# Two graph layers, neighbour-max gather then masked attention, over eight batches

A Trainium2 kernel in raw Bass, and a series of changes to it. Each change is traced through the code, then its result is given.

The kernel runs rounds over eight batches of 16 tiles of 128 rows, and the attention over a batch is worked off in two sweeps during the next round, with the last batch's in `last_batch`. GpSimd gathers neighbour rows from a DRAM table by indices that the DVE finds, the DVE takes the maximum over them, and the PE transposes and multiplies the rows into `ps_l`, from which ACT saves `h_acc` and `s1_acc`. For attention, ACT turns `edge` tiles into a blocking term, DVE and ACT build exponentials of leaky scores, and the DVE writes rows scaled by the reciprocal sums into `hz` for the PE. The SP queue loads and stores tiles, edges and parked halves of the exponentials. Each engine has its own instruction stream, and counting semaphores such as `S["s_copied"]`, `S["h_saved"]`, `S["blocked_ready"]` and `S["av_done"]` order them, with `order` ordering DVE operations among themselves.

## The inputs

The reference program's inputs, by name, type and shape:

~~~text
x: float32 [8, 2048, 256]
adj: int32 [8, 2048, 2048]
L0_gnn_W: float32 [512, 256]
L0_gnn_b: float32 [256]
L1_gnn_W: float32 [256, 256]
L1_gnn_a: float32 [512, 1]
~~~

## The kernel

This version passes the check below. Parts that the changes do not touch are left out, as marked.

~~~python
from contextlib import ExitStack
import concourse.bass as bass
from concourse import mybir
fp32 = mybir.dt.float32
bf16 = mybir.dt.bfloat16
i32 = mybir.dt.int32
u8 = mybir.dt.uint8
ALU = mybir.AluOpType
ACT = mybir.ActivationFunctionType
AX = mybir.AxisListType
P = 128
NB, N, C = 8, 2048, 256
TILES = N // P
HALF = N // 2
KEEP = 25
ROWS = N + 1
WORD = 8
WORDS = N // WORD
CHUNKS = (13, 12)
PAIRS = TILES // 2
N_FIRST = 6
EPS = 1e-5
EXP_AND_LN = 6
SLOPE = 0.4
BLOCKED = 1e30
PIECE = 512
C_ID, C_IOTA = 0, P
C_PACK = C_IOTA + WORD
C_ONE = C_PACK + 16
C_KEY = C_ONE + P
C_COLS = C_KEY + WORDS
# ... lines 32 to 34 left out
    def mark(self, instruction):
        instruction.then_inc(self.sem, 1)
        self.n += 1
        return self.n
def graph_layers(nc, x, adj, W0, b0, W1, a1, const_f, const_i, out):
    ctx = ExitStack()
    with ctx:
        def sb(name, shape, dt):
            return ctx.enter_context(nc.sbuf_tensor(name, shape, dt))
        def ps(name, shape, dt):
            return ctx.enter_context(nc.psum_tensor(name, shape, dt))
        def sem(name):
            return ctx.enter_context(nc.semaphore(name))
        table = [nc.dram_tensor(f"h_table{u}", (ROWS, C), fp32).ap() for u in range(2)]
        edges_t = nc.dram_tensor("edges_t", (NB * N, N), u8).ap()
        p_rest = nc.dram_tensor("p_rest", (TILES, P, HALF), fp32).ap()
        x1_dram = nc.dram_tensor("x1_rows", (NB * N, C), fp32).ap()
# ... lines 52 to 122 left out
        S = {n: sem(n) for n in (
# ... lines 124 to 145 left out
        LAST = NB * TILES - 1
        last_out0 = ps_n[:, 0:C]
        EARLY = N - P
        SLOTS = 8
        def blocked_of(j):
            return nbt if j % 4 == 0 else gb[0][:, j % 4 * 4 - 4:j % 4 * 4, :].rearrange("p k c -> p (k c)").bitcast(bf16)
        def p_of(j):
            if j % 4 >= 2:
                return lk[j % 2]
            return stage[:, :, :].rearrange("p m n -> p (m n)").bitcast(fp32)[:, j % 2 * N:(j % 2 + 1) * N]
# ... lines 156 to 175 left out
        def _(sp):
# ... lines 177 to 185 left out
            def load_l(tb, b, t, u):
                sp.dma_start(xl[u][:, :], x_rows[bass.ds(b * N + t * P, P), :]).then_inc(l_in[u], 16)
                sp.dma_start(hl[u][:, 0, :], table[tb][t * P:(t + 1) * P, :]).then_inc(l_in[u], 16)
            def load_edge(bt_, t, u):
                sp.dma_start(edge[u][:, :, :], edges_t[bass.ds(bt_ * N + (t % 8) * 2 * P, 2 * P), :]
                             .rearrange("(k p) n -> p k n", p=P)).then_inc(edge_in[u], 16)
# ... lines 192 to 201 left out
            sp.dma_start(val[0][:, 0:2 * C], a1.rearrange("f a -> a f").to_broadcast([P, 2 * C])).then_inc(S["weights_in"], 16)
            sp.sem_inc(S["edges_stored"], 16)
            sp.wait_ge(S["ones_ready"], 1)
            for tb in range(2):
# ... lines 206 to 214 left out
            def store_edges(b, q):
                g4 = b * 4 + q
                sp.wait_ge(S["edges_ready"], (g4 * 4 + 4) * 2)
                sp.wait_ge(S["edges_stored"], g4 * 16 + 16)
                at = 4 * P * (q % 2)
                sp.dma_start(edges_t.rearrange("(b m p) n -> b p m n", p=P, m=TILES)[bass.ds(b, 1)]
                             .rearrange("b p m n -> p (b m) n")[:, :, q * 4 * P:(q + 1) * 4 * P],
                             stage[:, :, at:at + 4 * P]).then_inc(S["edges_stored"], 16)
            store_edges(0, 0)
            def store_p(i, jj):
                sp.wait_ge(S["exp_ready"], firsts(i) + 1)
                sp.wait_ge(p_in[jj], seconds(i) // 2 * 16)
                sp.dma_start(p_rest[i % 32], lk[jj][:, HALF:N]).then_inc(p_stored[jj], 16)
            def load_p(i, jj):
                sp.wait_ge(p_stored[jj], (seconds(i) // 2 + 1) * 16)
                sp.wait_ge(S["av_done"], i)
                sp.dma_start(lk[jj][:, 0:HALF], p_rest[i % 32 - 16]).then_inc(p_in[jj], 16)
            def step(b, tb, t, n, a, l, e, w, last, new, old):
                v = b * TILES + t
                u = t % 2
                it = (b - 1) * 32 + t * 2
                sweep, before = t // 8 % 2, (t - 1) // 8 % 2
                if old and before:
                    load_p(it - 1, 1)
                    if last and t == 15:
                        load_p(it, 0)
                if n:
                    m = (b + 1) * PAIRS + t - N_FIRST
                    sp.wait_ge(hn_stored[u], (b + 1) * 64 + (t - N_FIRST) // 2 * 16)
                    load_xn(m, xn[u][:, :, :], xn_in[u])
                if e:
                    nt = (t + 1) % 16
                    eb = b - 1 + (t + 1) // 16
                    if t == 15:
                        sp.wait_ge(S["edges_stored"], 16 * 4 * eb + 16 * 5)
                    if w:
                        sp.wait_ge(S["blocked_ready"], (b - 1) * 16 + min(2 * t, 16))
                    load_edge(eb, nt, nt % 2)
                    if last and t == 15:
                        load_edge(eb, 1, 1)
                if l and not (b == NB - 1 and t == 15):
                    sp.wait_ge(S["cat_transposed"], v)
                    sp.wait_ge(S["stats_ready"], PAIRS + v)
                    if t == 15:
                        for k in range(2):
                            sp.wait_ge(hn_stored[k], b * 64 + 128)
                        load_l(1 - tb, b + 1, 0, 0)
                    else:
                        load_l(tb, b, t + 1, (t + 1) % 2)
                if old and not before and l:
                    store_p(it - 2, 0)
                if new and sweep:
                    load_p(it + 1, 1) if last and t == 15 else load_p(it, 0)
                if a:
                    sp.wait_ge(S["signed"], v + 5)
                    load_adj(v + 6, u)
                if l:
                    sp.wait_ge(S["stats_ready"], PAIRS + v + 1)
                    sp.dma_start(x1_dram[bass.ds(v * P, P), :], x1[u][:, :]).then_inc(x1_stored[u], 16)
                if old and not before and l:
                    store_p(it - 1, 1)
                if n:
# ... lines 277 to 279 left out
                    store_hn(1 - tb, t - N_FIRST, m, u, xn[u][:, :, :])
                if t % 4 == 3 and l and not (last and t == 15):
                    store_edges(b + (t + 1) // 16, (t + 1) // 4 % 4)
            def load_xo(bt_, h, f):
                sp.wait_ge(S["res_ready"], f)
                for u in range(2):
                    sp.wait_ge(x1_stored[u], bt_ * 128 + 128)
                sp.dma_start(xo[:, :, :], x1_dram[bass.ds(bt_ * N + h * HALF, HALF), :]
                             .rearrange("(k p) c -> p k c", p=P)).then_inc(S["xo_in"], 16)
            def store_out(bt_, h, f):
                sp.wait_ge(S["res_ready"], f + 1)
                sp.dma_start(out_rows[bass.ds(bt_ * N + h * HALF, HALF), :].rearrange("(k p) c -> p k c", p=P),
                             go[:, :, :]).then_inc(S["out_stored"], 16)
            def round_(b, tb, first=False, last=False):
                for t in range(TILES):
                    step(b, tb, t, n=0 <= t - N_FIRST < PAIRS and not last, a=not (last and t >= 10),
                         l=True, e=t == 15 or (not first and t < 7),
                         w=not first and not (b == 1 and t == 0), last=last, new=not first,
                         old=not first and not (b == 1 and t == 0))
                    if not first:
                        if t == 1 and not (b == 1):
                            store_out(b - 2, 1, b * 2 - 3)
                        if t == 4:
                            load_xo(b - 1, 0, b * 2 - 2)
                        if t == 9:
                            store_out(b - 1, 0, b * 2 - 2)
                        if t == 12:
                            load_xo(b - 1, 1, b * 2 - 1)
            round_(0, 0, first=True)
            round_(1, 1)
            for b in range(2, NB - 1):
                round_(b, b % 2)
            round_(NB - 1, 1, last=True)
            def last_batch():
                for t in range(2, PAIRS):
                    sp.wait_ge(S["blocked_ready"], (NB - 1) * TILES + 2 * t - 2)
                    load_edge(NB - 1, t, t % 2)
                    if t == 3:
                        store_out(NB - 2, 1, 2 * NB - 3)
# ... lines 319 to 322 left out
                for q in range(4):
                    sp.wait_ge(bank_added, 2 * q + 2)
                    rows = (NB - 1) * N + q * 4 * P
                    src = go[:, 4 * q:4 * q + 4, :] if q < 2 else go_last[:, 4 * q - 8:4 * q - 4, :]
                    sp.dma_start(out_rows[rows:rows + 4 * P, :].rearrange("(k p) c -> p k c", p=P), src
                                 ).then_inc(S["out_stored"], 16)
# ... lines 329 to 331 left out
        def _(pool):
            nc.gpsimd.memset(zeros[:, :], 0.0).then_inc(S["zeros_ready"], 1)
            pool.wait_ge(S["zrow_stored"], 32)
            for b in range(NB):
# ... lines 336 to 338 left out
                for t in range(TILES):
                    g, u, k = b * TILES + t, t % 2, 0
                    pool.wait_ge(S["idx_ready"], g + 1)
                    for c, n in enumerate(CHUNKS):
                        pool.wait_ge(maxed[c], g + 1)
                        for s in range(n):
                            if g == LAST and c == 1 and s >= SLOTS:
                                pool.wait_ge(S["signed"], NB * TILES)
                                pool.indirect_dma_start(go_last[:, s - SLOTS, :], None, table[tb],
# ... lines 348 to 356 left out
        def _(act):
            def sign(k, a, u):
                act.wait_ge(adj_in[u], k * 16 + 16)
                act.wait_ge(S["words_done"], a)
                nc.scalar.activation(sg[:, :], ad[u][:, :], ACT.Sign).then_inc(S["signed"], 1)
            def evacuate_signs(a, col, half):
                tiles = slice(half * PAIRS, (half + 1) * PAIRS)
                act.wait_ge(S["signs_transposed"], 2 * a + half + 1)
                nc.scalar.activation(bits[:, tiles, :], sgt.rearrange("p (m n) -> p m n", n=P), ACT.Square
                                     ).then_inc(S["bits_ready"], 1)
                act.wait_ge(S["edges_stored"], a // 4 * 16)
                nc.scalar.activation(stage[:, tiles, col:col + P], sgt.rearrange("p (m n) -> p m n", n=P), ACT.Relu
                                     ).then_inc(S["edges_ready"], 1)
            def scale_words(a):
                act.wait_ge(S["words_done"], a + 1)
                nc.scalar.activation(wb[:, :], words, ACT.Identity, scale=float(1 << 20)).then_inc(S["words_scaled"], 1)
            def root(q, u, cols):
                act.wait_ge(S["stats_ready"], q + 1)
                nc.scalar.activation(lnv[u][:, cols], mv[u][:, cols, 1], ACT.Ln, bias=EPS).then_inc(S["ln_ready"], 1)
                act.wait_ge(S["ln_ready"], q + 1)
                nc.scalar.activation(rs0[u][:, cols], lnv[u][:, cols], ACT.Exp, scale=-0.5).then_inc(S["rs0_ready"], 1)
            def norm_pair(q, u, rows):
                act.wait_ge(S["norm_ready"], q + 1)
                for k in range(2):
                    ins = nc.scalar.activation(rows[:, k, :], rows[:, k, :], ACT.Relu,
                                               bias=nmr[u][:, k:k + 1], scale=rs[u][:, k:k + 1])
                ins.then_inc(S["hn_ready"], 1)
            def first_norms():
                act.wait_ge(S["stats_ready"], PAIRS)
                nc.scalar.activation(ln_first[:, :], mv_first[:, :, 1], ACT.Ln, bias=EPS).then_inc(S["ln_ready"], PAIRS)
                act.wait_ge(S["ln_ready"], PAIRS)
                nc.scalar.activation(rs0_first[:, :], ln_first[:, :], ACT.Exp, scale=-0.5).then_inc(S["rs0_ready"], PAIRS)
                act.wait_ge(S["norm_ready"], PAIRS)
                for m in range(PAIRS):
                    for k in range(2):
                        row = first_rows(m)[:, k, :]
                        ins = nc.scalar.activation(row, row, ACT.Relu, bias=nmr_first[:, 2 * m + k:2 * m + k + 1],
                                                   scale=rs_first[:, 2 * m + k:2 * m + k + 1])
                    ins.then_inc(S["hn_ready"], 1)
            def load_tables():
                act.add_instruction(mybir.InstLoadActFuncSet(
                    name=nc.get_next_instruction_name(), engine=mybir.EngineType.Activation,
                    act_func_set_id=EXP_AND_LN, ins=[], outs=[]))
            def first_masks(a):
                sign(a // 2, a, a % 2)
                evacuate_signs(a, a * P, 0)
                evacuate_signs(a, a * P, 1)
                scale_words(a)
            load_tables()
            first_masks(0)
            first_norms()
            for a in range(1, 4):
                first_masks(a)
            def blocked(i, k, jj, u):
                act.wait_ge(edge_in[u], k * 16 + 16)
                act.wait_ge(S["val_ready"], firsts(i))
                nc.scalar.activation(nbt[:, :], edge[u][:, jj, :], ACT.Identity, scale=BLOCKED, bias=-BLOCKED
                                     ).then_inc(S["blocked_ready"], 1)
            def relu_part(i, j, jj):
                act.wait_ge(S["val_ready"], firsts(i) + 1)
                act.wait_ge(S["av_done"], i)
                act.wait_ge(p_stored[jj], firsts(i) // 2 * 16)
# ... lines 419 to 431 left out
            def step(b, i, u, t, n, a, l, new, old, fl):
                v = b * TILES + i * 2 + u
                k = b * PAIRS + i
                it = (b - 1) * 32 + i * 4 + u * 2
                sweep, before = t // 8 % 2, (t - 1) // 8 % 2
                j = i * 4 + u * 2 - 16 * sweep
                j1 = j - 1 if t % 8 else 15
                j2 = j - 2 if t % 8 else 14
                start, rest = new and not sweep, old and not before
                if start:
                    blocked(it, (b - 1) * 4 + i, 0, u)
                if rest:
                    exp_part(it - 2, j2, 0)
                    relu_part(it - 1, j1, 1)
                if v == LAST:
                    act.wait_ge(half_transposed, 1)
                    nc.scalar.copy(hcat[:, 0:2, :], ps_t[:, 0:C].rearrange("p (k n) -> p k n", n=P)).then_inc(half_copied, 1)
                    act.wait_ge(maxed[0], LAST + 2)
                    for j in range(4):
                        last_blocked(j)
                    act.wait_ge(S["edges_stored"], 16 + 16 * 4 * NB)
                    act.wait_ge(S["s_copied"], NB)
                    for j in range(2):
                        act.wait_ge(val_early, j + 1)
# ... lines 456 to 469 left out
                if l:
                    root(PAIRS + v, u, slice(0 if n else 2, 3))
                if a:
                    evacuate_signs(v + 4, (v + 4) % 8 * P, 0)
                if l:
                    act.wait_ge(S["norm_ready"], PAIRS + v + 1)
                    nc.scalar.activation(y1[:, :], x1[u][:, :], ACT.Relu, bias=nmr[u][:, 2:3], scale=rs[u][:, 2:3]
                                         ).then_inc(S["y1_ready"], 1)
                if a:
                    evacuate_signs(v + 4, (v + 4) % 8 * P, 1)
                if rest:
                    exp_part(it - 1, j1, 1)
                if l:
                    act.wait_ge(S["y1_transposed"], v + 1)
                    nc.scalar.copy(h1t[:, :, :], ps_t[:, 0:C].rearrange("p (k n) -> p k n", n=P)
                                   ).then_inc(S["h1t_ready"], 1)
                if start:
                    if not t:
                        act.wait_ge(S["s_copied"], b)
                    relu_part(it, j, 0)
                if t == 0 and new:
# ... lines 491 to 493 left out
                if l:
                    act.wait_ge(S["h_done"], v + 1)
                    if not (b == 0):
                        act.wait_ge(S["s_copied"], b)
                        act.wait_ge(S["h_copied"], b)
                    nc.scalar.copy(h_acc[:, bass.ds(i * 2 + u, 1), :].rearrange("p a c -> p (a c)"), ps_l[:, 0:C + 1])
                    nc.scalar.copy(s1_acc[:, bass.ds((i * 2 + u) * P, P)], ps_l[:, 384:384 + P]).then_inc(S["h_saved"], 1)
                if a:
                    scale_words(v + 4)
                if n:
                    norm_pair(PAIRS + v, u, xn[u])
            def round_(b, first=False, last=False):
                def pair(i, t0):
                    for u in range(2):
                        t = t0 + u
                        one = b == 1
                        fl = {1: b * 2 - 3, 9: b * 2 - 2}.get(t) if not first and not (one and t == 1) else None
                        step(b, i, u, t, n=0 <= t - N_FIRST < PAIRS and not last, a=not (last and t >= 12),
                             l=True, new=not first, old=not first and not (one and t == 0), fl=fl)
                for i in range(PAIRS):
                    pair(i, 2 * i)
            def last_blocked(j):
                act.wait_ge(edge_in[j // 2 % 2], ((NB - 1) * 4 + j // 4) * 16 + 16)
                act.wait_ge(S["val_ready"], (NB - 1) * TILES + max(j - 3, 0))
                nc.scalar.activation(blocked_of(j)[:, :], edge[j // 2 % 2][:, j % 2, :], ACT.Identity, scale=BLOCKED,
                                     bias=-BLOCKED).then_inc(S["blocked_ready"], 1)
            def last_relu(j):
                act.wait_ge(S["val_ready"], (NB - 1) * TILES + j + 1)
                act.wait_ge(S["s_copied"], NB + (j >= 2))
                act.wait_ge(S["av_done"], (NB - 1) * 32 + max(j - 2, 1))
                e = EARLY if j < 2 else 0
                nc.scalar.activation(p_of(j)[:, e:N], val[j % 2][:, e:N], ACT.Relu, scale=1 - SLOPE, bias=s2p[:, j:j + 1]
                                     ).then_inc(S["relu_ready"], 1)
            def last_exp(j):
                act.wait_ge(S["leaky_ready"], (NB - 1) * TILES + j + 1)
                nc.scalar.activation(p_of(j)[:, :], p_of(j)[:, :], ACT.Exp, bias=nb[:, j:j + 1], accum_out=za[:, j:j + 1]
                                     ).then_inc(S["exp_ready"], 1)
            def last_batch():
                last_relu(0)
                last_relu(1)
                last_exp(0)
# ... lines 535 to 545 left out
                for q in range(8):
                    act.wait_ge(bank_done, q + 1)
                    dst = go[:, 2 * q:2 * q + 2, :] if q < 4 else go_last[:, 2 * q - 8:2 * q - 6, :]
                    nc.scalar.activation(dst, last_bank(q).rearrange("p (k c) -> p k c", c=C), ACT.Gelu
                                         ).then_inc(bank_gelu, 1)
            round_(0, first=True)
            round_(1)
            for b in range(2, NB - 1):
                round_(b)
            round_(NB - 1, last=True)
            last_batch()
        @block.vector
        def _(dve):
            order = S["order"]
            V = nc.vector
# ... lines 561 to 586 left out
            def normaliser(o, q, u, cols):
                mean, var = mv[u][:, cols, 0], mv[u][:, cols, 1]
                dve.wait_ge(S["rs0_ready"], q + 1)
                dve.wait_ge(order, o.n)
                n = o.mark(V.tensor_tensor(lt[:, 0, cols], rs0[u][:, cols], rs0[u][:, cols], ALU.mult))
                dve.wait_ge(order, n)
                n = o.mark(V.scalar_tensor_tensor(out=lt[:, 1, cols], in0=var, scalar=EPS, in1=lt[:, 0, cols],
                                                  op0=ALU.add, op1=ALU.mult))
                dve.wait_ge(order, n)
                n = o.mark(V.tensor_scalar(lt[:, 0, cols], lt[:, 1, cols], -0.5, 1.5, ALU.mult, ALU.add))
                dve.wait_ge(order, n)
                n = o.mark(V.tensor_tensor(rs[u][:, cols], rs0[u][:, cols], lt[:, 0, cols], ALU.mult))
                dve.wait_ge(order, n)
                V.scalar_tensor_tensor(out=nmr[u][:, cols], in0=mean, scalar=-1.0, in1=rs[u][:, cols],
                                       op0=ALU.mult, op1=ALU.mult).then_inc(S["norm_ready"], 1)
# ... lines 602 to 604 left out
            def search(o, a, u, find_words, find_nodes):
                nodes = cand[:, :, :].rearrange("p k w -> p (k w)")
                work = cand2[:, :, :].rearrange("p k w -> p (k w)")
                nw = nn = o.n
                if find_words:
                    dve.wait_ge(S["words_read"], a + 1)
                if find_nodes:
                    dve.wait_ge(order, nn)
                    nn = o.mark(V.tensor_tensor(cand2[:, :, :], hi[:, :].unsqueeze(2).to_broadcast([P, KEEP, WORD]),
                                                cf[:, C_IOTA:C_IOTA + WORD].unsqueeze(1).to_broadcast([P, KEEP, WORD]),
                                                ALU.subtract))
                if find_words:
                    dve.wait_ge(order, nw)
                    nw = o.mark(V.max(top[:, 0:8], wv[:, :]))
                if find_nodes:
                    dve.wait_ge(order, nn)
                    nn = o.mark(V.scalar_tensor_tensor(out=cand[:, :, :], in0=bt[:, :, :], scalar=0.0,
                                                       in1=cand2[:, :, :], op0=ALU.is_gt, op1=ALU.mult))
                if find_words:
                    dve.wait_ge(order, nw)
                    nw = o.mark(V.match_replace(wt[:, :], top[:, 0:8], wv[:, :], 0.0))
                if find_nodes:
                    dve.wait_ge(order, nn)
                    nn = o.mark(V.max(top2[:, 0:8], nodes))
                for r in range(1, 4):
                    if find_words:
                        dve.wait_ge(order, nw)
                        nw = o.mark(V.max(top[:, 8 * r:8 * r + 8], wt[:, :]))
                    if find_nodes:
                        dve.wait_ge(order, nn)
                        nn = o.mark(V.match_replace(work, top2[:, 8 * r - 8:8 * r], nodes if r == 1 else work, 0.0))
                    if find_words and r < 3:
                        dve.wait_ge(order, nw)
                        nw = o.mark(V.match_replace(wt[:, :], top[:, 8 * r:8 * r + 8], wt[:, :], 0.0))
                    if find_words and r == 3:
                        dve.wait_ge(order, nw)
                        nw = o.mark(V.tensor_copy(topi[:, :], top[:, 0:KEEP]))
                    if find_nodes:
                        dve.wait_ge(order, nn)
                        nn = o.mark(V.max(top2[:, 8 * r:8 * r + 8], work))
                if find_words:
                    dve.wait_ge(order, nw)
                    o.mark(V.tensor_scalar(hi[:, :], topi[:, :], 5, 0xFFFF8, ALU.logical_shift_right, ALU.bitwise_and))
                    o.mark(V.tensor_tensor(bt[:, :, :], topi[:, :].unsqueeze(2).to_broadcast([P, KEEP, WORD]),
                                           ci[:, :].unsqueeze(1).to_broadcast([P, KEEP, WORD]), ALU.bitwise_and))
                if find_nodes:
                    dve.wait_ge(order, nn)
                    V.tensor_scalar(idx[u][:, :], top2[:, 0:KEEP], -1.0, float(N), ALU.mult, ALU.add
                                    ).then_inc(S["idx_ready"], 1)
            def chunk_max(o, c, g, u=0):
                dve.wait_ge(gathered[c], (g + 1) * (16 * CHUNKS[c]))
                if c > 0:
                    dve.wait_ge(maxed[c - 1], g + 2)
                dst = gb[1][:, 0, :] if c == 0 else hl[u][:, 1, :]
                if c:
                    dve.wait_ge(S["cat_transposed"], g)
                V.tensor_reduce(dst, gb[c][:, :, :].rearrange("p k c -> p c k"), AX.X, ALU.max).then_inc(maxed[c], 1)
# ... lines 662 to 691 left out
            def item_value(o, i, j, jj):
                if not (i < 2):
                    dve.wait_ge(S["leaky_ready"], firsts(i) - 1)
                dve.wait_ge(S["blocked_ready"], firsts(i) + 1)
                dve.wait_ge(order, o.n)
                for p in range(0, N, PIECE):
# ... lines 698 to 702 left out
            def item_bounds(o, i, j):
                dve.wait_ge(S["val_ready"], firsts(i) + 2)
                dve.wait_ge(order, o.n)
                n = o.mark(V.tensor_reduce(m_t[:, :], m_p[:, :, :], AX.X, ALU.max))
                dve.wait_ge(order, n)
                o.mark(V.tensor_scalar(m_a[:, 1, :], m_t[:, :], -SLOPE, None, ALU.mult))
                n = o.mark(V.scalar_tensor_tensor(out=m_a[:, 0, :], in0=m_t[:, :], scalar=SLOPE - 1,
                                                  in1=s2n[:, bass.ds(j, 2)], op0=ALU.mult, op1=ALU.add))
                dve.wait_ge(order, n)
                o.mark(V.scalar_tensor_tensor(out=nb[:, bass.ds(j, 2)], in0=m_a[:, 0, :], scalar=0.0,
                                              in1=m_a[:, 1, :], op0=ALU.min, op1=ALU.add))
            def item_leaky(o, i, jj):
# ... lines 715 to 719 left out
                ins.then_inc(S["leaky_ready"], 1)
            def item_rows(o, i, j, jj, sweep):
                if sweep == 0:
                    dve.wait_ge(S["exp_ready"], firsts(i) + 1)
                    n = o.mark(V.reciprocal(rz[:, bass.ds(j, 1)], za[:, bass.ds(j, 1)]))
                    dve.wait_ge(order, n)
                dve.wait_ge(S["av_done"], i)
                V.tensor_scalar(hz[jj][:, :], (h_all if i < (NB - 1) * 32 else h_acc)[:, bass.ds(j, 1), 0:C].rearrange("p a c -> p (a c)"),
                                rz[:, bass.ds(j, 1)], None, ALU.mult).then_inc(S["hz_ready"], 1)
# ... lines 729 to 743 left out
            def take_s2(o, b):
                o.mark(V.tensor_scalar(s2p[:, :], h_acc[:, :, C], 1 - SLOPE, None, ALU.mult))
                V.tensor_scalar(s2n[:, :], h_acc[:, :, C], SLOPE - 1, None, ALU.mult).then_inc(S["s_copied"], 1)
            def last_chunk_max(o, u):
                rows = go_last
                dve.wait_ge(gathered[1], LAST * 16 * CHUNKS[1] + SLOTS * 16)
                dve.wait_ge(maxed[0], LAST + 2)
                dve.wait_ge(S["signed"], NB * TILES)
                n0 = o.mark(V.tensor_reduce(rows[:, 4, :], gb[1][:, 0:SLOTS + 1, :].rearrange("p k c -> p c k"), AX.X, ALU.max))
                item_rows(o, (NB - 1) * 32 - 1, TILES - 1, 1, 1)
                dve.wait_ge(last_gathered, 16 * (CHUNKS[1] - SLOTS))
                n = o.mark(V.tensor_tensor(rows[:, 5:7, :], rows[:, 0:2, :], rows[:, 2:4, :], ALU.max))
                dve.wait_ge(order, n)
                n = o.mark(V.tensor_tensor(rows[:, 7, :], rows[:, 5, :], rows[:, 6, :], ALU.max))
                dve.wait_ge(order, n)
                dve.wait_ge(S["cat_transposed"], LAST)
                V.tensor_tensor(hl[u][:, 1, :], rows[:, 7, :], rows[:, 4, :], ALU.max).then_inc(maxed[1], 1)
            def value_piece(j, q, p0, p1):
# ... lines 762 to 764 left out
            def early_value(o, j):
                dve.wait_ge(S["h_saved"], LAST)
                dve.wait_ge(S["blocked_ready"], (NB - 1) * TILES + j + 1)
                dve.wait_ge(S["leaky_ready"], (NB - 1) * TILES)
                for q in range(3):
                    ins = value_piece(j, q, q * EARLY // 3, (q + 1) * EARLY // 3)
                ins.then_inc(val_early, 1)
            def late_value(o, j):
                dve.wait_ge(S["h_saved"], LAST + 1)
                value_piece(j, 3, EARLY, N).then_inc(S["val_ready"], 1)
            def last_value(o, j):
                dve.wait_ge(S["blocked_ready"], (NB - 1) * TILES + j + 1)
                dve.wait_ge(S["leaky_ready"], (NB - 1) * TILES + j - 1)
                dve.wait_ge(order, o.n)
                for q in range(4):
                    ins = value_piece(j, q, q * PIECE, (q + 1) * PIECE)
                ins.then_inc(S["val_ready"], 1)
# ... lines 782 to 785 left out
            def early_leaky(j):
                dve.wait_ge(relu_early, j + 1)
                last_leaky(j, 0, EARLY)
            def late_leaky(j):
                dve.wait_ge(S["relu_ready"], (NB - 1) * TILES + j + 1)
                last_leaky(j, EARLY if j < 2 else 0, N).then_inc(S["leaky_ready"], 1)
            def early_s2(o):
                dve.wait_ge(S["h_saved"], LAST)
                o.mark(V.tensor_scalar(s2p[:, 0:TILES - 1], h_acc[:, 0:TILES - 1, C], 1 - SLOPE, None, ALU.mult))
                V.tensor_scalar(s2n[:, 0:TILES - 1], h_acc[:, 0:TILES - 1, C], SLOPE - 1, None, ALU.mult
                                ).then_inc(S["s_copied"], 1)
            def late_s2(o):
                dve.wait_ge(S["h_saved"], LAST + 1)
                o.mark(V.tensor_scalar(s2p[:, TILES - 1:TILES], h_acc[:, TILES - 1, C:C + 1], 1 - SLOPE, None, ALU.mult))
                V.tensor_scalar(s2n[:, TILES - 1:TILES], h_acc[:, TILES - 1, C:C + 1], SLOPE - 1, None, ALU.mult
                                ).then_inc(S["s_copied"], 1)
            def last_batch(o):
                first = (NB - 1) * 32
                late_value(o, 0)
                late_value(o, 1)
                dve.wait_ge(S["s_copied"], NB)
                item_bounds(o, first, 0)
                late_leaky(0)
                late_leaky(1)
                late_s2(o)
                last_value(o, 2)
                dve.wait_ge(S["s_copied"], NB + 1)
                item_rows(o, first, 0, 0, 0)
                last_value(o, 3)
                item_bounds(o, first + 2, 2)
                item_rows(o, first + 1, 1, 1, 0)
                flush(o, 2 * NB - 3)
                for j in range(2, TILES):
                    late_leaky(j)
                    if j > 2:
                        item_rows(o, first + j - 1, j - 1, 1 - j % 2, 0)
                    if j + 2 < TILES:
                        last_value(o, j + 2)
                        if j % 2:
                            item_bounds(o, first + j + 1, j + 1)
                item_rows(o, first + TILES - 1, TILES - 1, 1, 0)
                dve.wait_ge(S["xo_in"], (2 * NB - 2) * 16 + 16)
                dve.wait_ge(xo_last_in, 16)
                dve.wait_ge(order, o.n)
                for q in range(8):
                    dve.wait_ge(bank_gelu, q + 1)
                    dst = go[:, 2 * q:2 * q + 2, :] if q < 4 else go_last[:, 2 * q - 8:2 * q - 6, :]
                    add = xo[:, 2 * q:2 * q + 2, :] if q < 4 else xo_last[:, 2 * q - 8:2 * q - 6, :]
                    V.tensor_tensor(dst, dst, add, ALU.add).then_inc(bank_added, 1)
            def step(o, b, i, u, t, n, words, nodes, l, g, new, old, fl):
                v = b * TILES + i * 2 + u
                it = (b - 1) * 32 + i * 4 + u * 2
                sweep, before = t // 8 % 2, (t - 1) // 8 % 2
                j = i * 4 + u * 2 - 16 * sweep
                j1 = j - 1 if t % 8 else 15
                j2 = j - 2 if t % 8 else 14
                if v == LAST:
                    item_rows(o, it - 2, j2, 0, 1)
                    item_rows(o, it - 1, j1, 1, 1)
                    early_s2(o)
                    early_value(o, 0)
                    early_value(o, 1)
                    item_rows(o, it, j, 0, 1)
                    last_chunk_max(o, u)
                    early_leaky(0)
                else:
                    chunk_max(o, 1, v, u)
                if new:
                    if not t:
                        take_s1(o, b)
                    if not sweep:
                        item_value(o, it, j, 0)
                if old and v < LAST:
                    if t == 1:
                        dve.wait_ge(S["h_copied"], b)
                    item_rows(o, it - 2, j2, 0, before)
                    if not t:
                        item_rows(o, it - 1, j1, 1, before)
                if old and not before:
                    item_leaky(o, it - 1, 1)
                if new and not t:
                    take_s2(o, b)
                if words:
                    read_words(o, v + 3)
                if l:
                    if n:
                        m = (b + 1) * PAIRS + i * 2 + u - N_FIRST
                        dve.wait_ge(xn_in[u], b * 64 + (i - N_FIRST // 2) * 16 + 16)
                        dve.wait_ge(S["hn_ready"], m - 1)
                        o.mark(V.bn_stats(bn6[:, 0, :], xn[u][:, 0, :]))
                        n3 = o.mark(V.bn_stats(bn6[:, 1, :], xn[u][:, 1, :]))
                    dve.wait_ge(S["out0_done"], v + 1)
                    dve.wait_ge(l_in[u], (b * PAIRS + i) * 32 + 32)
                    dve.wait_ge(x1_stored[u], (b * PAIRS + i) * 16)
                    n1 = o.mark(V.scalar_tensor_tensor(out=x1[u][:, :], in0=last_out0 if v == LAST else ps_l[:, 0:C], scalar=0.0,
                                                       in1=xl[u][:, :], op0=ALU.max, op1=ALU.add))
                    dve.wait_ge(order, n1)
                    n1 = o.mark(V.bn_stats(bn6[:, 2, :], x1[u][:, :]))
                    if n:
                        dve.wait_ge(order, n3)
                        o.mark(V.bn_aggr(mv[u][:, 0, :], bn6[:, 0, :]))
                        o.mark(V.bn_aggr(mv[u][:, 1, :], bn6[:, 1, :]))
                    dve.wait_ge(order, n1)
                    V.bn_aggr(mv[u][:, 2, :], bn6[:, 2, :]).then_inc(S["stats_ready"], 1)
                if nodes:
                    search(o, v + 3, u, words, nodes)
                if l:
                    normaliser(o, PAIRS + v, u, slice(0 if n else 2, 3))
                if g:
                    chunk_max(o, 0, v + 1)
                if fl is not None:
                    flush(o, fl)
                if new and not sweep:
                    item_value(o, it + 1, j + 1, 1)
                if new and sweep == 0:
                    if not t:
                        dve.wait_ge(S["s_copied"], b)
                    item_bounds(o, it, j)
                if old and t and v < LAST:
                    item_rows(o, it - 1, j1, 1, before)
                if new and not sweep:
                    item_leaky(o, it, 0)
                if v == LAST:
                    early_leaky(1)
            def round_(b, first=False, last=False):
                def pair(i, t0):
                    o = Order(order)
                    for u in range(2):
                        t = t0 + u
                        one = b == 1
                        fl = {1: b * 2 - 3, 9: b * 2 - 2}.get(t) if not first and not (one and t == 1) else None
                        step(o, b, i, u, t, n=0 <= t - N_FIRST < PAIRS and not last,
                             words=not (last and t >= 13), nodes=not (last and t >= 14),
                             l=True, g=not (last and t == 15),
                             new=not first, old=not first and not (one and t == 0), fl=fl)
                    end_order(o)
                for i in range(PAIRS):
                    pair(i, 2 * i)
            round_(0, first=True)
            round_(1)
            for b in range(2, NB - 1):
                round_(b)
            round_(NB - 1, last=True)
            last_batch(Order(order))
        @block.tensor
        def _(pe):
            T = nc.tensor
# ... lines 933 to 941 left out
            def make_words(a):
                pe.wait_ge(S["bits_ready"], 2 * a + 2)
                pe.wait_ge(S["edges_ready"], 2 * a + 2)
                for m in range(TILES):
                    T.matmul(words[:, m * 16:(m + 1) * 16], bits[:, m, :], pack, start=True, stop=True)
                T.matmul(keyed, one_row, key_row, start=True, stop=False)
                for m in range(TILES):
# ... lines 949 to 1001 left out
            def step(b, i, u, t, a, l, old):
                v = b * TILES + i * 2 + u
                it = (b - 1) * 32 + i * 4 + u * 2
                if l:
                    pe.wait_ge(l_in[u], (b * PAIRS + i) * 32 + 32)
                    pe.wait_ge(maxed[1], v + 2)
                    pe.wait_ge(S["h_saved"], v)
                    for k in range(4):
                        ins = T.transpose(ps_t[:, k * P:(k + 1) * P], hl[u][:, k // 2, k % 2 * P:(k % 2 + 1) * P], ident)
                    ins.then_inc(S["cat_transposed"], 1)
                    pe.wait_ge(S["cat_ready"], v + 1)
                    for k in range(4):
                        T.matmul(ps_l[:, 0:C], hcat[:, k, :], w0[:, k, :], start=k == 0, stop=False)
                    T.matmul(ps_l[:, 0:C], ones[:, :], bias0[:, :], start=False, stop=True).then_inc(S["out0_done"], 1)
                if old and t % 8 == 1:
                    open_sweep(b * 2 - 2 + t // 8)
                if old:
                    av(it - 2, 0)
                if a:
                    transpose_signs(v + 4)
                if l:
                    pe.wait_ge(S["y1_ready"], v + 1)
                    for k in range(2):
                        ins = T.transpose(ps_t[:, k * P:(k + 1) * P], y1[:, k * P:(k + 1) * P], ident)
                    ins.then_inc(S["y1_transposed"], 1)
                if a:
                    make_words(v + 4)
                if l:
                    pe.wait_ge(S["h1t_ready"], v + 1)
                    for k in range(2):
                        T.matmul(ps_l[:, 0:C + 1], h1t[:, k, :], w1[:, k, :], start=k == 0, stop=k == 1)
                    for k in range(2):
                        ins = T.matmul(ps_l[:, 384:384 + P], wa1[:, k, :], h1t[:, k, :], start=k == 0, stop=k == 1)
                    ins.then_inc(S["h_done"], 1)
                if old:
                    av(it - 1, 1)
                    if t % 8 == 0:
                        close_sweep()
# ... lines 1040 to 1084 left out
            pe.wait_ge(S["weights_ready"], 1)
            def round_(b, first=False, last=False):
                def pair(i, t0):
                    for u in range(2):
                        t = t0 + u
                        if last and t == 15:
                            last_tile()
                        else:
                            step(b, i, u, t, a=not (last and t >= 12), l=True, old=not first and not (b == 1 and t == 0))
                for i in range(PAIRS):
                    pair(i, 2 * i)
# ... lines 1096 to 1115 left out
def kernel(x, adj, L0_gnn_W, L0_gnn_b, L1_gnn_W, L1_gnn_a):
# ... lines 1117 to 1123 left out
    args = [nc.dram_tensor(k, a.shape, mybir.dt.from_np(a.dtype), kind="ExternalInput").ap() for k, a in arrays.items()]
    out = nc.dram_tensor("out_0", (NB, N, C), fp32, kind="ExternalOutput").ap()
# ... lines 1126 to 1128 left out
~~~

## The check

Each version is built for the chip and then run in the instruction-level simulator with its race detector on. The run must end, and the outputs must be finite and agree with the reference within bounds. A version can fail by a data race (a PSUM bank conflict among them), a semaphore race, a deadlock, NaN or inf, wrong values, a read of memory that it has not written, or a refusal by the build. The simulator fills memory that was never written with NaN and refuses most reads of bytes that still belong to an earlier tile.

## Change 1, to the kernel above

~~~diff
--- before.py
+++ after.py
@@ -519,7 +519,7 @@
                                      bias=-BLOCKED).then_inc(S["blocked_ready"], 1)
             def last_relu(j):
                 act.wait_ge(S["val_ready"], (NB - 1) * TILES + j + 1)
-                act.wait_ge(S["s_copied"], NB + (j >= 2))
+                act.wait_ge(S["s_copied"], NB + 1)
                 act.wait_ge(S["av_done"], (NB - 1) * 32 + max(j - 2, 1))
                 e = EARLY if j < 2 else 0
                 nc.scalar.activation(p_of(j)[:, e:N], val[j % 2][:, e:N], ACT.Relu, scale=1 - SLOPE, bias=s2p[:, j:j + 1]
@@ -803,13 +803,12 @@
                 first = (NB - 1) * 32
                 late_value(o, 0)
                 late_value(o, 1)
-                dve.wait_ge(S["s_copied"], NB)
+                late_s2(o)
+                dve.wait_ge(S["s_copied"], NB + 1)
                 item_bounds(o, first, 0)
                 late_leaky(0)
                 late_leaky(1)
-                late_s2(o)
                 last_value(o, 2)
-                dve.wait_ge(S["s_copied"], NB + 1)
                 item_rows(o, first, 0, 0, 0)
                 last_value(o, 3)
                 item_bounds(o, first + 2, 2)
~~~

The change calls `late_s2` before the first `item_bounds` of the last batch, moves the DVE's wait for `NB + 1` on `S["s_copied"]` there, and makes every `last_relu` wait for that count. Two things are to be checked: whether `S["s_copied"]` can reach `NB + 1` without any `last_relu` having run, and whether the `s2p` and `s2n` columns are written before `last_relu` and `item_bounds` read them.

`S["s_copied"]` gets one increment from `take_s2` in each of rounds 1 to 7, one from `early_s2` in the step of `LAST` and one from `late_s2`: 7 + 1 + 1 = 9, which is `NB + 1`. `late_s2` waits only for `S["h_saved"]` at `LAST + 1`, a count that `late_value(o, 0)`, two calls in front of it, already waits for. ACT raises it inside `step`, and `round_(NB - 1, last=True)` stands ahead of ACT's `last_batch()`, where the first `last_relu` is. In the DVE's `last_batch`, the first wait on `relu_ready`, in `late_leaky(0)`, now comes behind `late_s2`. So 9 is reached with no `last_relu` run.

`early_s2` writes columns 0 to 14, `late_s2` column 15. The value 9 contains both increments, so every `s2n` write is complete before `item_bounds(o, first, 0)`. For `s2p`, the marked operation of `early_s2` is covered by `dve.wait_ge(order, o.n)` in `normaliser`, and ACT waits for that step's `norm_ready`. Column 15 is read by `last_relu(15)`, which needs `val_ready` from `last_value(o, 15)`; that call first waits for `order` past the marked operation of `late_s2`.

Verdict: it passes the check.

Result: the version passed the check.

## Change 2, to the kernel above

~~~diff
--- before.py
+++ after.py
@@ -234,6 +234,11 @@
                 u = t % 2
                 it = (b - 1) * 32 + t * 2
                 sweep, before = t // 8 % 2, (t - 1) // 8 % 2
+                if last and t == 15:
+                    sp.wait_ge(S["edges_stored"], 16 * 4 * b + 16 * 5)
+                    sp.wait_ge(S["blocked_ready"], b * 16)
+                    load_edge(b, 0, 0)
+                    load_edge(b, 1, 1)
                 if old and before:
                     load_p(it - 1, 1)
                     if last and t == 15:
@@ -250,8 +255,6 @@
                     if w:
                         sp.wait_ge(S["blocked_ready"], (b - 1) * 16 + min(2 * t, 16))
                     load_edge(eb, nt, nt % 2)
-                    if last and t == 15:
-                        load_edge(eb, 1, 1)
                 if l and not (b == NB - 1 and t == 15):
                     sp.wait_ge(S["cat_transposed"], v)
                     sp.wait_ge(S["stats_ready"], PAIRS + v)
@@ -293,7 +296,7 @@
             def round_(b, tb, first=False, last=False):
                 for t in range(TILES):
                     step(b, tb, t, n=0 <= t - N_FIRST < PAIRS and not last, a=not (last and t >= 10),
-                         l=True, e=t == 15 or (not first and t < 7),
+                         l=True, e=(t == 15 and not last) or (not first and t < 7),
                          w=not first and not (b == 1 and t == 0), last=last, new=not first,
                          old=not first and not (b == 1 and t == 0))
                     if not first:
~~~

The change moves the SP queue's loads of the last batch's first two `edge` buffers to the start of the final round's last step, ahead of its `load_p` calls. Two things are to be checked: whether the awaited counts of `S["edges_stored"]` and `S["blocked_ready"]` can be reached before those `load_p` calls are issued, and whether every earlier read of `edge[0]` and `edge[1]` has finished by then.

With `b` = 7 the waits ask for `edges_stored` at 448 + 80 = 528 and `blocked_ready` at 112. `sp.sem_inc` gives 16. `store_edges(0, 0)` and the 31 calls at `t % 4 == 3` give 32 × 16 = 512, the last issued at `t` = 11 of this round, so only DMA completion is left. ACT makes a round's `blocked` calls in steps 0 to 7; SP's own `min(2 * t, 16)` counts two per step. In step 14 SP waited for `stats_ready` at `PAIRS + v + 1`. That needs `out0_done` at 127, which the PE raises after `h_saved` reaches 126, and ACT raises that in its step 13, behind those `blocked` calls. Neither count needs a `load_p` of step 15.

`edge[u]` is read by `blocked`, four tiles per buffer in each of rounds 1 to 7, two reads per tile: 7 × 16 = 112. The wait for 112 stands ahead of both `load_edge` calls, so all those reads have finished. `e` is now false in this step, so each buffer is loaded once, taking `edge_in[u]` from 28 × 16 = 448 to the 464 that `last_blocked(0)` and `last_blocked(2)` await.

Verdict: it passes the check.

Result: the version passed the check.

## Change 3, on top of change 2

~~~diff
--- before.py
+++ after.py
@@ -522,7 +522,7 @@
                                      bias=-BLOCKED).then_inc(S["blocked_ready"], 1)
             def last_relu(j):
                 act.wait_ge(S["val_ready"], (NB - 1) * TILES + j + 1)
-                act.wait_ge(S["s_copied"], NB + (j >= 2))
+                act.wait_ge(S["s_copied"], NB + 1)
                 act.wait_ge(S["av_done"], (NB - 1) * 32 + max(j - 2, 1))
                 e = EARLY if j < 2 else 0
                 nc.scalar.activation(p_of(j)[:, e:N], val[j % 2][:, e:N], ACT.Relu, scale=1 - SLOPE, bias=s2p[:, j:j + 1]
@@ -806,13 +806,12 @@
                 first = (NB - 1) * 32
                 late_value(o, 0)
                 late_value(o, 1)
-                dve.wait_ge(S["s_copied"], NB)
+                late_s2(o)
+                dve.wait_ge(S["s_copied"], NB + 1)
                 item_bounds(o, first, 0)
                 late_leaky(0)
                 late_leaky(1)
-                late_s2(o)
                 last_value(o, 2)
-                dve.wait_ge(S["s_copied"], NB + 1)
                 item_rows(o, first, 0, 0, 0)
                 last_value(o, 3)
                 item_bounds(o, first + 2, 2)
~~~

The change places `late_s2` and the DVE's wait for `NB + 1` on `S["s_copied"]` ahead of the first `item_bounds` in `last_batch`, and has every `last_relu` wait for that count. Two things are to be checked: whether all reads of `s2p` and `s2n` follow the writes they need, and whether `S["h_saved"]` reaches `LAST + 1` without work that waits behind `last_relu`.

`early_s2` writes columns 0 to 14 and takes `s_copied` from 7, the `take_s2` calls of rounds 1 to 7, to 8; `late_s2` writes column 15 and takes it to 9. Every `item_bounds` of the last batch, from `s2n[:, 0:2]` to `s2n[:, 14:16]`, stands behind the DVE's wait for 9, which all nine increments are needed to reach. For `s2p`, `normaliser` in the step of `LAST` waits for `order` past the marked write of `early_s2`, and ACT waits for its `norm_ready`. Column 15 is read by `last_relu(15)`, behind `val_ready` from `last_value(o, 15)`, which waits for `order` past `late_s2`.

`h_saved` gets one increment per ACT `step`, 128 in all, in `round_` calls ahead of ACT's `last_batch()`. In the last step ACT asks for `s_copied` at `NB` and `val_early` at 1 and 2. `early_s2` and `early_value` raise these after `h_saved` at 127 and `blocked_ready` at 113 and 114, and `last_blocked` raises the latter earlier in that ACT step. `late_leaky(0)`, which does need a `last_relu`, follows `late_s2`, so no wait closes a circle.

Verdict: it passes the check.

Result: the version passed the check.

## Change 4, on top of change 1

~~~diff
--- before.py
+++ after.py
@@ -808,7 +808,9 @@
                 item_bounds(o, first, 0)
                 late_leaky(0)
                 late_leaky(1)
+                late_s2(o)
                 last_value(o, 2)
+                dve.wait_ge(S["s_copied"], NB + 1)
                 item_rows(o, first, 0, 0, 0)
                 last_value(o, 3)
                 item_bounds(o, first + 2, 2)
@@ -840,13 +842,14 @@
                 j2 = j - 2 if t % 8 else 14
                 if v == LAST:
                     item_rows(o, it - 2, j2, 0, 1)
-                    item_rows(o, it - 1, j1, 1, 1)
                     early_s2(o)
                     early_value(o, 0)
+                    item_rows(o, it - 1, j1, 1, 1)
                     early_value(o, 1)
+                    last_chunk_max(o, u)
                     item_rows(o, it, j, 0, 1)
-                    last_chunk_max(o, u)
                     early_leaky(0)
+                    item_rows(o, it + 1, j + 1, 1, 1)
                 else:
                     chunk_max(o, 1, v, u)
                 if new:
@@ -890,6 +893,8 @@
                     search(o, v + 3, u, words, nodes)
                 if l:
                     normaliser(o, PAIRS + v, u, slice(0 if n else 2, 3))
+                if v == LAST - 1:
+                    item_rows(o, it - 1, j1, 1, before)
                 if g:
                     chunk_max(o, 0, v + 1)
                 if fl is not None:
~~~

The change adds a `late_s2` call and wait in `last_batch`, reorders the last tile's `item_rows`, `early_value` and `last_chunk_max` calls, and adds an `item_rows` call in each of the last two steps. Two things are to be checked: whether the `s2p` and `s2n` writes stay ordered with their readers, and whether `item_rows` runs once per item, in an order its `S["av_done"]` waits allow.

The second `late_s2` stores column 15 again with the same products and takes `s_copied` from 9 to 10, while the readers ask for 9. Those readers, `item_bounds` at `j` = 14 and `last_relu(15)`, also wait for `val_ready` from `last_value` calls issued after it. All of this is in `last_batch`, behind every step of `round_(NB - 1, last=True)`.

In the step of `LAST - 1`, `b` = 7, `t` = 14 and `it` = 220. The new `if v == LAST - 1:` calls `item_rows(o, it - 1, j1, 1, before)`. The old `if old and t and v < LAST:` also holds there, 126 < 127, and makes the identical call. `before` is 1, so each call is one `tensor_scalar` into `hz[1]`. Both wait for `av_done` at `it - 1`, so the second wait is already met. Only `chunk_max(o, 0, v + 1)` stands between them, with no wait on `order` or `hz_ready`. Nothing orders the second write of `hz[1]` after the first, and `hz_ready` counts one item twice.

One step later comes a second fault: `last_chunk_max` runs item 223 ahead of item 222, and `item_rows(o, it + 1, j + 1, 1, 1)` repeats 223.

Verdict: it fails with a data race.

Result: the version failed with a data race.

~~~text
RaceCondition: Single-core race (core 0)
WRITE(hz1) without proper synchronization with prior op WRITE(hz1) which is DVE instruction #6211, but this WRITE is only synchronized with DVE instructions through #6209.
Prior Instruction I-29232 : DVE TensorScalarPtr wait:S[av_done]>=219 out=[dt.float32@hz1_set:[[256, 128], [1, 256]]] in=[dt.float32@h_all_set+2827:[[4112, 128], [1, 256]], dt.float32@rz_set+11:[[16, 128], [1, 1]]] op0=AluOpType.mult reverse0=False op1=AluOpType.bypass reverse1=False apply_transpose=False is_tensor_scalar_addr=False is_scalar_tensor_tensor=False is_tensor_tensor_scan=False negate_second_output=False  update:S[hz_ready]++1
[cut]
~~~
